# A change to a kernel

A Trainium2 kernel in raw Bass. Each change is traced through the code before it is run; then its result is given, and at the end why.

## The inputs

From the reference program:

~~~python
kernel_name = 'mk_gnn_ffn_d1_gnn_r8_d09e81'
~~~

The reference program's inputs, by name, type and shape:

~~~text
x: float32 [384, 1024]
src: int32 [6144]
dst: int32 [6144]
edge_type_5: int32 [6144]
L0_gnn_edge_type_weights: float32 [4]
L0_gnn_wq: float32 [1024, 1024]
L0_gnn_bq: float32 [1024]
L0_gnn_wk: float32 [1024, 1024]
L0_gnn_bk: float32 [1024]
L0_gnn_wv: float32 [1024, 1024]
L0_gnn_bv: float32 [1024]
L0_gnn_wiq: float32 [1024, 1024]
L0_gnn_biq: float32 [1024]
L0_gnn_wik: float32 [1024, 1024]
L0_gnn_bik: float32 [1024]
L0_gnn_wiv: float32 [1024, 1024]
L0_gnn_biv: float32 [1024]
L0_gnn_wo: float32 [1024, 1024]
L0_gnn_bo: float32 [1024]
L0_ffn_ln_g: float32 [1024]
L0_ffn_ln_b: float32 [1024]
L0_ffn_router_w: float32 [1024, 8]
L0_ffn_eg: float32 [8, 1024]
L0_ffn_eb: float32 [8, 1024]
L0_ffn_W1: float32 [8, 1024, 512]
L0_ffn_b1: float32 [8, 512]
L0_ffn_W2: float32 [8, 1024, 512]
L0_ffn_b2: float32 [8, 512]
L0_ffn_Wo: float32 [8, 512, 1024]
L0_ffn_bo: float32 [8, 1024]
~~~

## The kernel

This version passes the check below. Parts that the changes do not touch are left out, as marked.

~~~python
from contextlib import ExitStack, contextmanager
import numpy as np
import concourse.bass as bass
from concourse import mybir
from concourse.alu_op_type import AluOpType as ALU
F32 = mybir.dt.float32
F32R = mybir.dt.float32r
F16 = mybir.dt.float16
BF16 = mybir.dt.bfloat16
I32 = mybir.dt.int32
U32 = mybir.dt.uint32
ACT = mybir.ActivationFunctionType
AX = mybir.AxisListType.X
P = 128
N = 384
NT = N // P
D = 1024
KT = D // P
HEADS = 16
HD = D // HEADS
EDGES = 6144
EG = EDGES // P
NE = 8
HF = 512
HT = HF // P
EPS = 1e-5
NEG = -1e30
BIG = 3.0e38
CK = 4
CW = 512
CE = CK * CW
GNN_CHUNKS = 7 * 4
EXP_CHUNKS = 6
CAP = P
WIN = 2
PIECE = 12
def expert_order():
    order = []
    for e in range(NE + 1):
        if e < NE:
            order += [(e, 0), (e, 1), (e, 2), (e, 3)]
        if e > 0:
            order += [(e - 1, 4), (e - 1, 5)]
    return order
EXPERT_ORDER = expert_order()
LO_ON_POOL = (1, 4)
CHUNKS = GNN_CHUNKS + len(EXPERT_ORDER)
SLOT = [c % 3 for c in range(GNN_CHUNKS - 1)] + [4] + [(3, 0, 1, 2, 4)[j % 5] for j in range(len(EXPERT_ORDER))]
RAW = [c % 3 if c < 27 else (c - 27) % 5 for c in range(CHUNKS)]
FIRST = GNN_CHUNKS + 5
LAST = (NE - 2, NE - 1)
POOL_LO = {c for c in range(FIRST, CHUNKS - 3) if (c - FIRST) % 6 in LO_ON_POOL} | {CHUNKS - 2}
def nth(c):
    return sum(1 for k in range(c + 1) if (k in POOL_LO) == (c in POOL_LO))
def before(c):
    return max((p + 1 for p in range(c) if SLOT[p] == SLOT[c]), default=0)
def raw_before(c):
    return max((p for p in range(c) if RAW[p] == RAW[c]), default=None)
def raw_loads(c):
    return sum(1 for p in range(c + 1) if RAW[p] == RAW[c])
def gnn_ffn(nc, x, src, dst, ety, srcb, dstb, ew, wg, bcols, bo, lng, lnb, rw, egc, ebc, wf, b1, b2, be, out):
    ctx = ExitStack()
    with ctx:
        def sem(name):
            return ctx.enter_context(nc.semaphore(name))
        def psum(name, shape, dt=F32):
            return ctx.enter_context(nc.psum_tensor(name, shape, dt))
        def sb(stack, name, shape, dt):
            return stack.enter_context(nc.sbuf_tensor(name, shape, dt))
        raw = sb(ctx, "raw", [P, 3, CE], F32)
        hi = [sb(ctx, f"hi{s}", [P, CE], F32R) for s in range(3)]
        lo = [sb(ctx, f"lo{s}", [P, CE], F32R) for s in range(3)]
        ident = sb(ctx, "ident", [P, P], F32)
        small = sb(ctx, "small", [P, 70], F32)
        gbias = sb(ctx, "gbias", [P, 6, KT], F32)
        gnn = ExitStack()
        with gnn:
            xt_hi = sb(gnn, "xt_hi", [P, KT, N], F32R)
            xt_lo = sb(gnn, "xt_lo", [P, KT, N], F32R)
            t_hi = sb(gnn, "t_hi", [P, KT, N], F32R)
            t_lo = sb(gnn, "t_lo", [P, KT, N], F32R)
            v_hi = sb(gnn, "v_hi", [P, NT, D], F32R)
            v_lo = sb(gnn, "v_lo", [P, NT, D], F32R)
            mask8 = sb(gnn, "mask8", [P, NT, N], F32)
            with ExitStack() as early:
                xin = sb(early, "xin", [P, NT, D], F32)
                src_i = sb(early, "src_i", [P, 2, PIECE * P], I32)
                dst_i = sb(early, "dst_i", [P, 2, PIECE * P], I32)
                keyb = sb(early, "keyb", [P, PIECE * P], F32)
                eqt = sb(early, "eqt", [P, 2, WIN * P], F32)
            k_hi = sb(gnn, "k_hi", [P, KT, N], F32R)
            k_lo = sb(gnn, "k_lo", [P, KT, N], F32R)
            pr = sb(gnn, "pr", [P, 2, NT, N], F32)
            at_hi = sb(gnn, "at_hi", [P, 2, NT, N], F32R)
            at_lo = sb(gnn, "at_lo", [P, 2, NT, N], F32R)
            cols = sb(gnn, "cols", [P, 3, EG], I32)
            colf = sb(gnn, "colf", [P, 6, EG], F32)
            wterm = sb(gnn, "wterm", [P, 4, EG], F32)
            bits = sb(gnn, "bits", [P, 2, EG], I32)
            dump = sb(gnn, "dump", [P, EG], F32)
            later = sb(gnn, "later", [P, WIN * P], F32)
            ewb = sb(gnn, "ewb", [P, 4, 4], F32)
        q_hi, q_lo = xt_hi, xt_lo
        with ExitStack() as ffn:
            xres = sb(ffn, "xres", [P, NT, D], F32)
            lngb = sb(ffn, "lngb", [P, D], F32)
            lnbb = sb(ffn, "lnbb", [P, D], F32)
            bob = sb(ffn, "bob", [P, D], F32)
            with ExitStack() as last:
                yg = sb(last, "yg", [P, 2 * NT, D], F32)
            xg = sb(ffn, "xg", [P, 2, D], F32)
            xg_hi = sb(ffn, "xg_hi", [P, 2, KT, P], F32R)
            xg_lo = sb(ffn, "xg_lo", [P, 2, KT, P], F32R)
            hi.append(sb(ffn, "hi3", [P, CE], F32R))
            lo.append(sb(ffn, "lo3", [P, CE], F32R))
            with ExitStack() as over:
                over_wo_hi, over_wo_lo = sb(over, "over_wo_hi", [P, CE], F32R), sb(over, "over_wo_lo", [P, CE], F32R)
            raws = [raw[:, j, :] for j in range(3)] + [sb(ffn, f"raw{s}", [P, CE], F32)[:, :] for s in (3, 4)]
            hi += [sb(ffn, "hi4", [P, CE], F32R), over_wo_hi]
            lo += [sb(ffn, "lo4", [P, CE], F32R), over_wo_lo]
            with ExitStack() as rowbuild:
                brow_f = sb(rowbuild, "brow_f", [48, 2 * D], F32)
# ... lines 123 to 153 left out
        zbuf = nc.dram_tensor("z_rows", (N, D), F32, kind="Internal").ap()
        ybuf = nc.dram_tensor("y_rows", (LAST[0] * CAP, D), F32, kind="Internal").ap()
        mbuf = nc.dram_tensor("mask_rows", (N * N + WIN * P, 1), F32, kind="Internal").ap()
        mask_rows = mbuf[0:N * N, :].rearrange("(t p j) o -> p t (j o)", t=NT, p=P)
        ps = psum("ps", [P, 8, CW])
        B = [ps[:, i, :] for i in range(8)]
        raw_ready = [sem(f"raw_ready{s}") for s in range(5)]
        hi_done, lo_done, chunk_used = sem("hi_done"), sem("lo_done"), sem("chunk_used")
        pool_lo_done = sem("pool_lo_done")
        x_in = [sem(f"x_in{t}") for t in range(NT)]
        edges_in, bias_in, keys_in = sem("edges_in"), sem("bias_in"), [sem("keys_in0"), sem("keys_in1")]
# ... lines 165 to 199 left out
        def f0(e):
            return GNN_CHUNKS + 6 * e - 2
        def up_chunks(e):
            return f0(e) + (2 if e == 0 else 0)
# ... lines 204 to 211 left out
        HALVES = [(m, h) for m in range(6) for h in range(2)]
        NAMES = ["v1", "v2", "k1", "k2", "q1", "q2"]
        GATHERS = [(0, 0), (0, 1), (1, 0), (1, 1), (2, 0), (2, 1)]
        YG_SLOT = [0, 2, 4, 1, 3, 5]
        last_rows = raws[RAW[71]][:, 0:2 * NT * P].rearrange("p (e t s) -> p e t s", e=2, t=NT)
        last_slots = hi[SLOT[71]][:, D:D + 2 * NT * P].rearrange("p (e t s) -> p e t s", e=2, t=NT)
        y_hi = [hi[SLOT[c]][:, 0:D] for c in (71, 72)]
        y_lo = [lo[SLOT[c]][:, 0:D] for c in (71, 72)]
        slot_gate = r3[:, 7, 0:2]
        lg, eq, ranked, oh1, gates, oh2, pos, tmp, posm, over_gate = (r8[:, j, :, :] for j in range(10))
        SUM_BANKS = [(0, 1), (5, 6), (2, 7)]
        def banks(group):
            return B[0:4] if group % 2 == 0 else B[4:8]
        def f32(ap):
            return ap.bitcast(F32)
        def wait_lo(engine, c):
            engine.wait_ge(pool_lo_done if c in POOL_LO else lo_done, nth(c))
        @contextmanager
        def crowded(engine, at_end=None):
            engine.wait_ge(most_ready, 1)
            tokens = engine.value_load(most[0:1, 0:1])
            with engine.If(tokens > CAP):
                with engine.Fori(0, NE) as e:
                    yield e
                if at_end is not None:
                    engine.wait_ge(*at_end)
        block = ctx.enter_context(nc.Block())
        @block.sync
        def _(sp):
# ... lines 241 to 243 left out
            def load(c):
                if raw_before(c) is not None:
                    wait_lo(sp, raw_before(c))
                srcw = wg[c] if c < GNN_CHUNKS else wf[EXPERT_ORDER[c - GNN_CHUNKS][0], EXPERT_ORDER[c - GNN_CHUNKS][1]]
                sp.dma_start(raws[RAW[c]], srcw).then_inc(raw_ready[RAW[c]], 16)
            for c in range(30):
                load(c)
# ... lines 251 to 265 left out
            for c in (30, 31):
                load(c)
            for t in range(NT):
                sp.wait_ge(z_ready, t + 1)
                sp.dma_start(zbuf[t * P:(t + 1) * P, :], xf[:, t, :]).then_inc(z_stored, 16)
                load(32 + t)
            def y_store(e, par):
                sp.wait_ge(y_ready, e + 1)
                sp.dma_start(ybuf[e * CAP:(e + 1) * CAP, :], y[:, par, :]).then_inc(y_stored[par], 16)
            stores = 0
            for c in range(35, CHUNKS):
                if stores < LAST[0] and c == min(f0(stores + 2) + 8, CHUNKS - 1):
                    y_store(stores, stores % 2)
                    stores += 1
                load(c)
            with crowded(sp, at_end=(over_added, NE * (NT - 1))) as e:
                sp.wait_ge(over_expert, e + 1)
                sp.wait_ge(over_sel, e + 1)
                for j in range(EXP_CHUNKS):
                    if j >= 3:
                        sp.wait_ge(over_w_lo, e * EXP_CHUNKS + (j - 2))
                    sp.dma_start(raws[j % 3], wf[bass.ds(e, 1), j].rearrange("o p c -> (o p) c")).then_inc(over_raw[j % 3], 16)
                for j, a in enumerate((egc, ebc)):
                    sp.dma_start(over_cols[:, j, :], a[:, bass.ds(e, 1), :].rearrange("p o k -> p (o k)")).then_inc(over_cols_in, 16)
                for t in range(1, NT):
                    if t > 1:
                        sp.wait_ge(over_turned, e * (NT - 1) + (t - 1))
                    sp.dma_start(xg[:, 1, :], zbuf[t * P:(t + 1) * P, :]).then_inc(over_z_in, 16)
            for n in range(2 * NT):
                rows, cut = slice(n % NT * P, (n % NT + 1) * P), slice(n // NT * CW, (n // NT + 1) * CW)
                sp.wait_ge(out_ready, n + 1)
                sp.dma_start(out[rows, cut], xres[:, n % NT, cut]).then_inc(stored, 16)
            sp.wait_ge(stored, 16 * 2 * NT)
        @block.gpsimd
        def _(pool):
            chain = [0]
            def link(ins):
                chain[0] += 1
                ins.then_inc(pool_chain, 1)
                pool.wait_ge(pool_chain, chain[0])
            pool.memset(halfneg, -0.5).then_inc(consts_ready, 1)
            link(pool.memset(ident[:, :], 0.0))
            pool.affine_select(out=ident[:, :], in_=ident[:, :], compare_op=ALU.not_equal, fill=1.0, base=0,
                               pattern=[[-1, P]], channel_multiplier=1).then_inc(consts_ready, 1)
            link(pool.memset(later[:, :], 1.0))
            pool.affine_select(out=later[:, :], in_=later[:, :], compare_op=ALU.is_gt, fill=0.0, base=0,
                               pattern=[[1, WIN * P]], channel_multiplier=-1).then_inc(consts_ready, 1)
            pool.iota(dump[:, :].rearrange("p (g w) -> p g w", w=WIN), pattern=[[0, EG // WIN], [P, WIN]], base=N * N, channel_multiplier=1,
                      allow_small_or_imprecise_dtypes=True).then_inc(consts_ready, 1)
            for t in range(NT):
                pool.wait_ge(stats_ready, t + 1)
                link(pool.tensor_scalar(rs[:, t:t + 1], mv[:, t, 1:2], EPS, None, ALU.add))
                pool.tensor_tensor(rs[:, 3 + t:4 + t], rs[:, t:t + 1], halfneg, ALU.pow).then_inc(rstd_ready, 1)
            link(pool.memset(mask8[:, :, :], NEG))
            for t in range(NT):
                pool.affine_select(out=mask8[:, t, t * P:(t + 1) * P], in_=mask8[:, t, t * P:(t + 1) * P], compare_op=ALU.not_equal,
                                   fill=0.0, base=0, pattern=[[-1, P]], channel_multiplier=1).then_inc(base_filled, 1)
            pool.wait_ge(base_stored, 16)
            for g in range(EG):
                pool.wait_ge(places_ready, g // PIECE + 1)
                if g and g % WIN == 0:
                    pool.wait_ge(scattered, 16 * g)
                pool.indirect_dma_start(out=mbuf[:, :], out_offset=bass.IndirectOffsetOnAxis(ap=bits[:, 1, g:g + 1], axis=0),
                                        in_=colf[:, 5, g:g + 1], in_offset=None).then_inc(scattered, 16)
            pool.wait_ge(scattered, 16 * EG)
            pool.dma_start(mask8[:, :, :], mask_rows).then_inc(mask_in, 16)
            for h in range(HEADS):
                pool.wait_ge(first_inverse, h + 1)
                pool.tensor_scalar(pr[:, h % 2, 0, :], pr[:, h % 2, 0, :], rinv[:, h % 2, 0:1], None,
                                   ALU.mult).then_inc(first_normalised, 1)
            pool.wait_ge(o_ready, HEADS)
            pool.memset(brow_f[:, :], 0.0).then_inc(rows_in, 1)
            link(pool.memset(sels[:, :], 0.0))
            for base in (0, -32):
                link(pool.affine_select(out=sels[:, :], in_=sels[:, :], compare_op=ALU.not_equal, fill=1.0, base=base,
                                        pattern=[[-1, NE]], channel_multiplier=1))
            pool.memset(ones16[:, :], 1.0).then_inc(ffn_consts, 1)
            link(pool.memset(later16[:, :], 1.0))
            pool.affine_select(out=later16[:, :], in_=later16[:, :], compare_op=ALU.is_gt, fill=0.0, base=0,
                               pattern=[[1, P]], channel_multiplier=-1).then_inc(ffn_consts, 1)
            pool.iota(slots16[:, :], pattern=[[1, P]], base=0, channel_multiplier=0,
                      allow_small_or_imprecise_dtypes=True).then_inc(ffn_consts, 1)
            pool.iota(tok16[:, :], pattern=[[P, NT]], base=0, channel_multiplier=1,
                      allow_small_or_imprecise_dtypes=True).then_inc(ffn_consts, 1)
            pool.iota(r8[:, 10, :, :], pattern=[[0, NT], [-1, NE]], base=NE, channel_multiplier=0,
                      allow_small_or_imprecise_dtypes=True).then_inc(ffn_consts, 1)
            pool.iota(r8[:, 11, :, :], pattern=[[0, NT], [CAP, NE]], base=0, channel_multiplier=0,
                      allow_small_or_imprecise_dtypes=True).then_inc(ffn_consts, 1)
            pool.wait_ge(resid_in, 16 * 6)
            for t in range(NT):
                pool.tensor_tensor(xres[:, t, :], xres[:, t, :], bob[:, :], ALU.add).then_inc(resid_ready, 1)
            for t in range(NT):
                for n in range(2):
                    pool.wait_ge(var_ready, 2 * t + n + 1)
                    pool.tensor_tensor(fr[:, t, 4 + 2 * n:5 + 2 * n], fr[:, t, n:n + 1], halfneg, ALU.pow).then_inc(fr_ready, 1)
            def split_lo(c):
                pool.wait_ge(hi_done, c + 1)
                pool.tensor_tensor(lo[SLOT[c]][:, :], raws[RAW[c]], f32(hi[SLOT[c]][:, :]), ALU.subtract).then_inc(pool_lo_done, 1)
            def gather_rows(n):
                t, j = GATHERS[n]
                pool.indirect_dma_start(out=yg[:, YG_SLOT[n], :], out_offset=None, in_=ybuf[:, :],
                                        in_offset=bass.IndirectOffsetOnAxis(ap=rows_u[:, j, t:t + 1], axis=0)).then_inc(y_rows_in[j][t], 16)
            def gather_tokens(e, par):
                pool.indirect_dma_start(out=xg[:, par, :], out_offset=None, in_=zbuf[:, :],
                                        in_offset=bass.IndirectOffsetOnAxis(ap=slot_tok[:, e:e + 1], axis=0)).then_inc(gathered[par], 16)
            def select(e, slot):
                pool.tensor_copy(selx[:, slot, :], sels[:, e:e + 1].to_broadcast([48, P])).then_inc(sel_set, 1)
            pool.wait_ge(z_stored, 16 * NT)
            pool.wait_ge(tok_ready, 1)
            gather_tokens(0, 0)
            gather_tokens(1, 1)
            select(0, 0)
            select(1, 1)
            pool.wait_ge(tok_ready, 2)
            select(2, 2)
            for e in range(NE):
                if e < NE - 2:
                    pool.wait_ge(xg_lo_done, 2 * e + 2)
                    gather_tokens(e + 2, e % 2)
                if e == NE - 1:
                    pool.wait_ge(rows_u_ready, 1)
                    pool.wait_ge(y_stored[0], 16 * 3)
                    pool.wait_ge(y_stored[1], 16 * 3)
                    for n in range(3):
                        gather_rows(n)
                for c in range(f0(e) + 3, min(f0(e) + 9, CHUNKS)):
                    if c in POOL_LO:
                        split_lo(c)
                if e == NE - 1:
                    pool.wait_ge(chunk_used, up_chunks(e) + 4)
                    for n in range(3, 6):
                        gather_rows(n)
                    for n in (4, 5):
                        t, j = GATHERS[n]
                        pool.wait_ge(rows_scaled, n - 3)
                        ins = pool.tensor_tensor(xres[:, t, :], xres[:, t, :], yg[:, YG_SLOT[n], :], ALU.add)
                        if n == 4:
                            link(ins)
                    ins.then_inc(tile_added, 1)
                if 1 <= e < NE - 2:
                    pool.wait_ge(chunk_used, f0(e) + 5)
                    select(e + 2, (e + 2) % 3)
        @block.scalar
        def _(act):
            for j, a in enumerate((src, dst, ety)):
                act.dma_start(cols[:, j, :], a).then_inc(edges_in, 16)
            act.dma_start(gbias[:, :, :], bcols).then_inc(bias_in, 16)
            act.dma_start(ewb[:, 0, :], ew.partition_broadcast(P)).then_inc(bias_in, 16)
            def keys(q):
                if q >= 2:
                    act.wait_ge(places_ready, q - 1)
                for a, b in ((src_i, srcb), (dst_i, dstb)):
                    act.dma_start(a[:, q % 2, :], b[q * PIECE * P:(q + 1) * PIECE * P].partition_broadcast(P)).then_inc(keys_in[q % 2], 16)
            def split_hi(c):
                act.wait_ge(raw_ready[RAW[c]], 16 * raw_loads(c))
                if before(c):
                    act.wait_ge(chunk_used, before(c))
                act.activation(hi[SLOT[c]][:, :], raws[RAW[c]], ACT.Copy).then_inc(hi_done, 1)
            chain = [0]
            def link(ins):
                chain[0] += 1
                ins.then_inc(act_chain, 1)
                act.wait_ge(act_chain, chain[0])
            for t in range(NT):
                if t == 1:
                    split_hi(0)
                act.wait_ge(x_turned, t + 1)
                for half in range(2):
                    act.activation(xt_hi[:, 4 * half:4 * half + 4, t * P:(t + 1) * P],
                                   B[2 * t + half][:, :].rearrange("p (k n) -> p k n", k=4), ACT.Copy).then_inc(x_hi, 1)
            split_hi(1)
            def evac(i):
                m, h = HALVES[i]
                group = i
                act.wait_ge(chunk_used, 2 * i + 2)
                if NAMES[m] == "v2":
                    for t in range(NT):
                        act.activation(v_hi[:, t, h * CW:(h + 1) * CW], banks(group)[t][:, :], ACT.Copy).then_inc(bank_hi, 1)
                    return
                to = {"v1": t_hi, "k1": t_hi, "q1": t_hi, "k2": k_hi, "q2": q_hi}[NAMES[m]]
                for b in range(4):
                    o = 4 * h + b
                    act.activation(to[:, o, :], banks(group)[b][:, 0:N], ACT.Identity,
                                   bias=gbias[:, m, o:o + 1]).then_inc(bank_hi, 1)
            for i in range(12):
                split_hi(2 * i + 2)
                split_hi(2 * i + 3)
                if i == 0:
                    act.wait_ge(bias_in, 32)
                    link(act.activation(ewb[:, 1, :], ewb[:, 0, :], ACT.Abs))
                    link(act.activation(ewb[:, 1, :], ewb[:, 1, :], ACT.Exp, scale=-1.0))
                    act.activation(ewb[:, 1, :], ewb[:, 1, :], ACT.Ln, bias=1.0).then_inc(types_ready, 1)
                if i < 4:
                    keys(i)
                evac(i)
            def exps(h):
                for i in range(NT):
                    act.wait_ge(score_max, NT * h + i + 1)
                    act.activation(pr[:, h % 2, i, :], pr[:, h % 2, i, :], ACT.Exp, scale=-1.0,
                                   bias=negmax[:, h % 2, i:i + 1], accum_out=rsum[:, h % 2, i:i + 1]).then_inc(exp_done, 1)
# ... lines 466 to 493 left out
            def scale_tokens(e, par):
                for a in range(2):
                    act.wait_ge(xg_turned, 2 * e + a + 1)
                    for k in range(4 * a, 4 * a + 4):
                        ins = act.activation(xg[:, par, k * P:(k + 1) * P], B[5 + a][:, (k % 4) * P:(k % 4 + 1) * P],
                                             ACT.Identity, scale=egb[:, 0, e, k:k + 1], bias=egb[:, 1, e, k:k + 1])
                    ins.then_inc(xg_scaled, 1)
                    act.wait_ge(xg_scaled, 2 * e + a + 1)
                    act.activation(xg_hi[:, par, 4 * a:4 * a + 4, :].rearrange("p k n -> p (k n)"), xg[:, par, a * CW:(a + 1) * CW],
                                   ACT.Copy).then_inc(xg_hi_done, 1)
            def sigmoid(e):
                act.wait_ge(x2_clipped, e + 1)
                act.activation(sg[:, :], x2c[:, :], ACT.Sigmoid).then_inc(sig_done, 1)
            def turned_hi(e, par):
                act.wait_ge(h_turned, e + 1)
                act.activation(ht_hi[:, par, :, :].rearrange("p k n -> p (k n)"), B[2], ACT.Copy).then_inc(ht_hi_done, 1)
            scale_tokens(0, 0)
            for e in range(NE):
                nxt = [k if FIRST <= k < CHUNKS else None for k in range(f0(e) + 3, f0(e) + 9)]
                if e:
                    turned_hi(e - 1, (e - 1) % 2)
# ... lines 515 to 541 left out
            with crowded(act) as e:
                act.wait_ge(over_expert, e + 1)
                for j in range(EXP_CHUNKS):
                    act.wait_ge(over_raw[j % 3], e * 32 + 16 * (j // 3 + 1))
                    act.activation(hi[j][:, :], raws[j % 3], ACT.Copy).then_inc(over_w_hi, 1)
                act.wait_ge(over_cols_in, e * 32 + 32)
                for t in range(1, NT):
# ... lines 549 to 561 left out
        def _(dve):
            chain = [0]
            def link(ins):
                chain[0] += 1
                ins.then_inc(dve_chain, 1)
                dve.wait_ge(dve_chain, chain[0])
            def split_lo(c):
                dve.wait_ge(hi_done, c + 1)
                dve.tensor_tensor(lo[SLOT[c]][:, :], raws[RAW[c]], f32(hi[SLOT[c]][:, :]), ALU.subtract).then_inc(lo_done, 1)
            def x_stats(t):
                dve.wait_ge(x_in[t], 16)
                for half in range(2):
                    link(dve.bn_stats(stat[:, t, 6 * half:6 * half + 6], xin[:, t, half * CW:(half + 1) * CW]))
                dve.bn_aggr(mv[:, t, :], stat[:, t, :]).then_inc(stats_ready, 1)
            def x_norm(t):
                dve.wait_ge(rstd_ready, t + 1)
                dve.tensor_scalar(xin[:, t, :], xin[:, t, :], mv[:, t, 0:1], rs[:, 3 + t:4 + t], ALU.subtract, ALU.mult).then_inc(normed, 1)
            def x_rest(t):
                for half in range(2):
                    dve.wait_ge(x_hi, 2 * t + half + 1)
                    cut = (slice(None), slice(4 * half, 4 * half + 4), slice(t * P, (t + 1) * P))
                    dve.tensor_tensor(xt_lo[cut], B[2 * t + half][:, :].rearrange("p (k n) -> p k n", k=4),
                                      f32(xt_hi[cut]), ALU.subtract).then_inc(x_lo, 1)
            x_stats(0)
            x_stats(1)
# ... lines 587 to 591 left out
            x_rest(1)
            split_lo(0)
            x_rest(2)
            split_lo(1)
            def evac(i):
                m, h = HALVES[i]
                group = i
                n0 = sum(NT if NAMES[HALVES[j][0]] == "v2" else 4 for j in range(i))
                if NAMES[m] == "v2":
                    for t in range(NT):
                        dve.wait_ge(bank_hi, n0 + t + 1)
                        cut = (slice(None), t, slice(h * CW, (h + 1) * CW))
                        ins = dve.tensor_tensor(v_lo[cut], banks(group)[t][:, :], f32(v_hi[cut]), ALU.subtract)
                    ins.then_inc(group_evacuated, 1)
                    return
                th, tl = {"v1": (t_hi, t_lo), "k1": (t_hi, t_lo), "q1": (t_hi, t_lo), "k2": (k_hi, k_lo),
                          "q2": (q_hi, q_lo)}[NAMES[m]]
                for b in range(4):
                    o = 4 * h + b
                    dve.wait_ge(bank_hi, n0 + b + 1)
                    ins = dve.scalar_tensor_tensor(out=tl[:, o, :], in0=banks(group)[b][:, 0:N], scalar=gbias[:, m, o:o + 1],
                                                   in1=f32(th[:, o, :]), op0=ALU.add, op1=ALU.subtract)
                ins.then_inc(group_evacuated, 1)
            def edge_columns():
# ... lines 616 to 619 left out
                dve.wait_ge(consts_ready, 4)
                link(dve.tensor_tensor(colf[:, 4, :], dump[:, :], colf[:, 2, :], ALU.subtract))
                dve.wait_ge(types_ready, 1)
                link(dve.tensor_scalar(ewb[:, 3, :], ewb[:, 0, :], 0.0, None, ALU.max))
# ... lines 624 to 654 left out
            for i in range(12):
                split_lo(2 * i + 2)
                split_lo(2 * i + 3)
                if i == 0:
                    edge_columns()
# ... lines 660 to 663 left out
            def maxima(h):
                if h >= 2:
                    dve.wait_ge(p_turned, NT * (h - 1))
                for i in range(NT):
                    dve.wait_ge(score_ready, NT * h + i + 1)
                    dve.tensor_tensor_reduce(out=pr[:, h % 2, i, :], in0=B[i][:, 0:N], in1=mask8[:, i, :],
                                             scale=-SCALE8, scalar=BIG, op0=ALU.add, op1=ALU.min,
                                             accum_out=negmax[:, h % 2, i:i + 1]).then_inc(score_max, 1)
            def normalise(h):
                dve.wait_ge(exp_done, NT * (h + 1))
                link(dve.reciprocal(rinv[:, h % 2, 1:NT], rsum[:, h % 2, 1:NT]))
                for i in range(1, NT):
                    dve.tensor_scalar(pr[:, h % 2, i, :], pr[:, h % 2, i, :], rinv[:, h % 2, i:i + 1], None,
                                      ALU.mult).then_inc(normalised, 1)
            def inverse(h):
                dve.wait_ge(exp_done, NT * h + 1)
                dve.reciprocal(rinv[:, h % 2, 0:1], rsum[:, h % 2, 0:1]).then_inc(first_inverse, 1)
# ... lines 681 to 683 left out
            for h in range(HEADS + 2):
                if h + 1 < HEADS:
                    maxima(h + 1)
                if h >= 2:
                    o, rows = h - 2, slice(HD * (h % 2), HD * (h % 2) + HD)
                    dve.wait_ge(o_hi_done, o + 1)
                    dve.scalar_tensor_tensor(out=t_lo[rows, o // 2, :], in0=B[6 + h % 2][rows, 0:N],
                                             scalar=gbias[rows, 1, o // 2:o // 2 + 1], in1=f32(t_hi[rows, o // 2, :]),
                                             op0=ALU.add, op1=ALU.subtract).then_inc(o_lo_done, 1)
                if h == 3:
                    split_lo(26)
                if h < HEADS:
                    for j in range(NT):
                        if j == NT - 1 and h + 1 < HEADS:
                            inverse(h + 1)
                        dve.wait_ge(at_hi_done, NT * h + j + 1)
                        dve.tensor_tensor(at_lo[:, h % 2, j, :], B[3 + j][:, 0:N], f32(at_hi[:, h % 2, j, :]),
                                          ALU.subtract).then_inc(at_lo_done, 1)
                if h + 1 < HEADS:
                    normalise(h + 1)
            split_lo(27)
            split_lo(28)
            dve.wait_ge(ffn_in, 16 * 9)
            link(dve.tensor_copy(brow[:, :], brow_f[:, :]))
            dve.tensor_tensor(brow[32:48, :], brow_f[32:48, :], f32(brow[32:48, :]), ALU.subtract).then_inc(rows_ready, 1)
            dve.wait_ge(rows_ready, 1)
            dve.wait_ge(resid_ready, NT)
            def both_stats(src, stat, to):
                for h in range(2):
                    ins = dve.bn_stats(stat[:, h, :], src[:, h * CW:(h + 1) * CW])
                link(ins)
                link(dve.bn_aggr(to, stat.rearrange("p a b -> p (a b)")))
            for t in range(NT):
# ... lines 717 to 728 left out
                link(dve.scalar_tensor_tensor(out=xf[:, t, :], in0=xres[:, t, :], scalar=mean, in1=lngb[:, :],
                                              op0=ALU.subtract, op1=ALU.mult))
                dve.wait_ge(fr_ready, 2 * t + 1)
                dve.scalar_tensor_tensor(out=xf[:, t, :], in0=xf[:, t, :], scalar=fr[:, t, 4:5], in1=lnbb[:, :],
# ... lines 733 to 736 left out
                if t > 0:
                    split_lo(28 + t)
                dve.wait_ge(fr_ready, 2 * t + 2)
                dve.wait_ge(xf_turned, 2 * t + 2)
                dve.tensor_scalar(xf[:, t, :], xf[:, t, :], fmv[:, t, 2:3], fr[:, t, 6:7], ALU.subtract, ALU.mult).then_inc(z_ready, 1)
            order, first_row = r8[:, 10, :, :], r8[:, 11, :, :]
            m1, m2, mx = r3[:, 0, :], r3[:, 1, :], r3[:, 2, :]
            def wide(v):
                return v.unsqueeze(2).to_broadcast([P, NT, NE])
            def largest(values, top, onehot):
                link(dve.tensor_reduce(top, values, AX, ALU.max))
                link(dve.tensor_tensor(eq, values, wide(top), ALU.is_equal))
                link(dve.tensor_tensor(ranked, eq, order, ALU.mult))
                link(dve.tensor_reduce(mx, ranked, AX, ALU.max))
                link(dve.tensor_tensor(onehot, ranked, wide(mx), ALU.is_equal))
            dve.wait_ge(ffn_consts, 6)
            dve.wait_ge(logits_ready, NT)
            link(dve.tensor_copy(lg, B[0][:, 0:NT * NE].rearrange("p (t e) -> p t e", t=NT)))
            largest(lg, m1, oh1)
            link(dve.scalar_tensor_tensor(out=gates, in0=oh1, scalar=NEG, in1=lg, op0=ALU.mult, op1=ALU.add))
            largest(gates, m2, oh2)
            dve.tensor_tensor(sel16[:, :, :], oh1, oh2, ALU.add).then_inc(sel_ready, 1)
            dve.tensor_tensor(r3[:, 7, :], m1, m2, ALU.subtract).then_inc(gap_ready, 1)
            dve.wait_ge(sel_ready, 1)
            link(dve.tensor_scalar(tmp, sel16[:, :, :], -1024.0, 1024.0, ALU.mult, ALU.add))
            dve.wait_ge(pos_ready, 1)
            link(dve.tensor_copy(pos, B[3][:, 0:NT * NE].rearrange("p (t e) -> p t e", t=NT)))
            link(dve.tensor_tensor(posm, pos, tmp, ALU.add))
            for e in range(NE):
                for t in range(NT):
                    ins = dve.tensor_scalar(slot_oh[:, e, t, :], slots16[:, :], posm[:, t, e:e + 1], None, ALU.is_equal)
                ins.then_inc(slot_oh_ready, 1)
                if e == 1:
                    dve.wait_ge(tok_summed, 2)
                    dve.tensor_copy(slot_tok[:, 0:2], B[2][:, 0:2]).then_inc(tok_ready, 1)
            early = (slice(None), slice(None), slice(0, LAST[0]))
            for j, oh in enumerate((oh1, oh2)):
                link(dve.tensor_tensor(tmp[early], oh[early], pos[early], ALU.mult))
                link(dve.tensor_reduce(r3[:, 5, :], tmp[early], AX, ALU.add))
                link(dve.tensor_tensor(tmp[early], oh[early], first_row[early], ALU.mult))
                link(dve.tensor_reduce(r3[:, 6, :], tmp[early], AX, ALU.add))
                link(dve.scalar_tensor_tensor(out=r3[:, 3 + j, :], in0=r3[:, 5, :], scalar=float(CAP - 1),
                                              in1=r3[:, 6, :], op0=ALU.min, op1=ALU.add))
            dve.tensor_copy(rows_u[:, :, :], r3[:, 3:5, :]).then_inc(rows_u_ready, 1)
            dve.wait_ge(gates_ready, 1)
            link(dve.tensor_tensor(over_gate, oh1, wide(r3[:, 8, :]), ALU.mult))
            link(dve.tensor_tensor(tmp, oh2, wide(r3[:, 9, :]), ALU.mult))
            link(dve.tensor_tensor(tmp, tmp, over_gate, ALU.add))
            link(dve.scalar_tensor_tensor(out=over_gate, in0=pos, scalar=float(CAP), in1=tmp, op0=ALU.is_ge, op1=ALU.mult))
            link(dve.scalar_tensor_tensor(out=gates, in0=pos, scalar=float(CAP), in1=tmp, op0=ALU.is_lt, op1=ALU.mult))
            for j, oh in enumerate((oh1, oh2)):
                link(dve.tensor_tensor(tmp[early], oh[early], gates[early], ALU.mult))
                link(dve.tensor_reduce(r3[:, 8 + j, :], tmp[early], AX, ALU.add))
            link(dve.tensor_reduce(r3[:, 2, 0:1], B[3][:, NT * NE:(NT + 1) * NE], AX, ALU.max))
            dve.tensor_copy(most[:, :], r3[:, 2, 0:1]).then_inc(most_ready, 1)
            dve.wait_ge(tok_summed, NE)
            dve.tensor_copy(slot_tok[:, 2:NE], B[7][:, 2:NE]).then_inc(tok_ready, 1)
            def tokens_lo(e, par):
                for a in range(2):
                    half = slice(4 * a, 4 * a + 4)
                    dve.wait_ge(xg_hi_done, 2 * e + a + 1)
                    dve.tensor_tensor(xg_lo[:, par, half, :].rearrange("p k n -> p (k n)"), xg[:, par, a * CW:(a + 1) * CW],
                                      f32(xg_hi[:, par, half, :]).rearrange("p k n -> p (k n)"), ALU.subtract).then_inc(xg_lo_done, 1)
            def hidden_lo(e, par):
                dve.wait_ge(ht_hi_done, e + 1)
                dve.tensor_tensor(ht_lo[:, par, :, :].rearrange("p k n -> p (k n)"), B[2],
                                  f32(ht_hi[:, par, :, :]).rearrange("p k n -> p (k n)"), ALU.subtract).then_inc(ht_lo_done, 1)
            def store_y(e, par):
                dve.wait_ge(chunk_used, f0(e + 1) + 6 if e < NE - 1 else CHUNKS)
                if e >= 2:
                    dve.wait_ge(y_stored[par], 16 * (e // 2))
                dve.tensor_scalar(y[:, par, :].rearrange("p (a n) -> p a n", a=2), ps[:, 3:5, :], 10000.0, -10000.0,
                                  ALU.min, ALU.max).then_inc(y_ready, 1)
            tokens_lo(0, 0)
            split_lo(31)
            split_lo(32)
            for e in range(NE):
                nxt = [k if FIRST <= k < CHUNKS and k not in POOL_LO else None for k in range(f0(e) + 3, f0(e) + 9)]
                if e:
                    hidden_lo(e - 1, (e - 1) % 2)
                if e >= 2:
                    store_y(e - 2, e % 2)
                if nxt[0]:
                    split_lo(nxt[0])
                if e == NE - 1:
                    dve.wait_ge(lo_done, nth(71))
                    for j in range(2):
                        for t in range(NT):
                            ins = dve.tensor_scalar(last_rows[:, j, t, :], slots16[:, :], posm[:, t, LAST[j]:LAST[j] + 1], None, ALU.is_equal)
                    ins.then_inc(last_oh, 1)
                if nxt[1]:
                    split_lo(nxt[1])
                dve.wait_ge(chunk_used, up_chunks(e) + 2)
                if e:
                    dve.wait_ge(h_ready, e)
                dve.tensor_scalar(x2c[:, :], B[1], 20.0, -20.0, ALU.min, ALU.max).then_inc(x2_clipped, 1)
                if nxt[2]:
                    split_lo(nxt[2])
                dve.wait_ge(sig_done, e + 1)
                link(dve.tensor_tensor(sg[:, :], x2c[:, :], sg[:, :], ALU.mult))
                if e + 1 < NE:
                    tokens_lo(e + 1, (e + 1) % 2)
                dve.wait_ge(chunk_used, up_chunks(e) + 4)
                if e:
                    dve.wait_ge(h_turned, e)
                link(dve.tensor_tensor(hh[:, :], B[0], sg[:, :], ALU.mult))
                dve.tensor_scalar(hh[:, :], hh[:, :], 10000.0, -10000.0, ALU.min, ALU.max).then_inc(h_ready, 1)
                for k in nxt[3:6]:
                    if k:
                        split_lo(k)
            def add_rows(n):
                t, j = GATHERS[n]
                dve.wait_ge(y_rows_in[j][t], 16)
                link(dve.scalar_tensor_tensor(out=xres[:, t, :], in0=yg[:, YG_SLOT[n], :], scalar=r3[:, 8 + j, t:t + 1],
                                              in1=xres[:, t, :], op0=ALU.mult, op1=ALU.add))
            def y_rest(e, cut):
                dve.scalar_tensor_tensor(out=y_lo[e][:, cut], in0=y[:, e, cut], scalar=slot_gate[:, e:e + 1], in1=f32(y_hi[e][:, cut]),
                                         op0=ALU.mult, op1=ALU.subtract).then_inc(y_lo_done, 1)
            hidden_lo(NE - 1, (NE - 1) % 2)
            store_y(NE - 2, (NE - 2) % 2)
            dve.wait_ge(last_oh_turned, 1)
            dve.tensor_copy(slot_gate, B[7][:, 0:2]).then_inc(slot_gates, 1)
            for n in range(3):
                add_rows(n)
            dve.wait_ge(y_hi_done, 1)
            y_rest(0, slice(0, D))
            add_rows(3)
            dve.wait_ge(chunk_used, CHUNKS)
            halves = [slice(0, CW), slice(CW, D)]
            for half in range(2):
                dve.tensor_scalar(y[:, 1, halves[half]], B[3 + half], 10000.0, -10000.0, ALU.min, ALU.max).then_inc(y_half, 1)
            for half in range(2):
                dve.wait_ge(y_hi_done, 2 + half)
                y_rest(1, halves[half])
            for half in range(2):
                for t in range(NT):
                    dve.wait_ge(last_summed, NT * half + t + 1)
                    if t == NT - 1:
                        dve.wait_ge(tile_added, 1)
                    dve.tensor_tensor(xres[:, t, halves[half]], xres[:, t, halves[half]], B[SUM_BANKS[t][half]],
                                      ALU.add).then_inc(out_ready, 1)
            dve.wait_ge(out_ready, 2 * NT)
            with crowded(dve) as e:
                dve.tensor_copy(fr[:, :, 7:8], over_gate[:, :, bass.ds(e, 1)])
                dve.tensor_copy(selx[:, 0, :], sels[:, bass.ds(e, 1)].to_broadcast([48, P])).then_inc(over_sel, 1)
                dve.wait_ge(over_sel, e + 1)
                for j in range(EXP_CHUNKS):
                    dve.wait_ge(over_w_hi, e * EXP_CHUNKS + (j + 1))
                    dve.tensor_tensor(lo[j][:, :], raws[j % 3], f32(hi[j][:, :]), ALU.subtract).then_inc(over_w_lo, 1)
                for t in range(1, NT):
                    step = e * (NT - 1) + t
                    dve.wait_ge(over_hi, step)
                    dve.tensor_tensor(xg_lo[:, 0, :, :].rearrange("p k n -> p (k n)"), xg[:, 0, :],
                                      f32(xg_hi[:, 0, :, :]).rearrange("p k n -> p (k n)"), ALU.subtract).then_inc(over_lo, 1)
                    dve.wait_ge(over_up, step)
                    dve.tensor_scalar(x2c[:, :], B[1], 20.0, -20.0, ALU.min, ALU.max).then_inc(over_clipped, 1)
# ... lines 893 to 899 left out
                    dve.tensor_tensor(ht_lo[:, 0, :, :].rearrange("p k n -> p (k n)"), B[2],
                                      f32(ht_hi[:, 0, :, :]).rearrange("p k n -> p (k n)"), ALU.subtract).then_inc(over_h_lo, 1)
                    dve.wait_ge(over_down, step)
                    dve.tensor_scalar(y[:, 0, :].rearrange("p (a n) -> p a n", a=2), ps[:, 3:5, :], 10000.0, -10000.0,
# ... lines 904 to 909 left out
        def _(pe):
            def three(o, a, b, first, last):
                for n, (s, m) in enumerate(((0, 0), (0, 1), (1, 0))):
                    ins = pe.matmul(o, a[s], b[m], start=first and n == 0, stop=last and n == 2)
                return ins
            pe.wait_ge(consts_ready, 2)
# ... lines 916 to 920 left out
            def weight(c, k, cut=slice(0, CW)):
                w = slice(k * CW + cut.start, k * CW + cut.stop)
                return hi[SLOT[c]][:, w], lo[SLOT[c]][:, w]
            def half(i):
                m, h = HALVES[i]
# ... lines 926 to 946 left out
            def scores(h):
                rows = slice(HD * (h % 2), HD * (h % 2) + HD)
                for i in range(NT):
                    if h > 0:
                        pe.wait_ge(score_max, 3 * (h - 1) + i + 1)
                    tok = slice(i * P, (i + 1) * P)
                    three(B[i][:, 0:N], (q_hi[rows, h // 2, tok], q_lo[rows, h // 2, tok]),
                          (k_hi[rows, h // 2, :], k_lo[rows, h // 2, :]), True, True).then_inc(score_ready, 1)
            def turn(h):
                pe.wait_ge(first_normalised, h + 1)
                pe.wait_ge(normalised, (NT - 1) * (h + 1))
                for j in range(NT):
                    if h > 0:
                        pe.wait_ge(at_lo_done, 3 * (h - 1) + j + 1)
                    for i in range(NT):
                        ins = pe.transpose(B[3 + j][:, i * P:(i + 1) * P], pr[:, h % 2, i, j * P:(j + 1) * P], ident[:, :])
                    ins.then_inc(p_turned, 1)
            def attend(h):
                if h >= 2:
                    pe.wait_ge(o_lo_done, h - 1)
                pair = slice((h // 2) * P, (h // 2 + 1) * P)
                for j in range(NT):
                    pe.wait_ge(at_lo_done, 3 * h + j + 1)
                    ins = three(B[6 + h % 2][:, 0:N], (v_hi[:, j, pair], v_lo[:, j, pair]),
                                (at_hi[:, h % 2, j, :], at_lo[:, h % 2, j, :]), j == 0, j == NT - 1)
                ins.then_inc(o_ready, 1)
# ... lines 973 to 986 left out
            def router(t):
                pe.wait_ge(xf_ready, t + 1)
                for k in range(KT):
                    if t and k % 4 == 0:
                        pe.wait_ge(xft_ready, 2 * (t - 1) + k // 4 + 1)
                    ins = pe.transpose(B[6 + k // 4][:, (k % 4) * P:(k % 4 + 1) * P], xf[:, t, k * P:(k + 1) * P], ident[:, :])
                    if k % 4 == 3:
                        ins.then_inc(xf_turned, 1)
                    if t == NT - 1 and k == 0:
                        ins.then_inc(chunk_used, 1)
                for k in range(KT):
# ... lines 998 to 1000 left out
            for t in range(NT):
                tok = slice(t * P, (t + 1) * P)
                for h in range(2):
                    for k in range(KT):
                        if t == 0:
                            wait_lo(pe, 24 + 2 * h + k // CK)
                            if h == 0:
                                pe.wait_ge(o_lo_done, 2 * k + 2)
                        elif k == 6 and h == 1:
                            router(t - 1)
                        ins = three(B[2 * t + h], (t_hi[:, k, tok], t_lo[:, k, tok]), weight(24 + 2 * h + k // CK, k % CK),
                                    k == 0, k == KT - 1)
                        if t == NT - 1 and (h, k) in ((0, CK), (1, 0), (1, CK - 1)):
                            ins.then_inc(chunk_used, 1)
                    ins.then_inc(proj_ready, 1)
# ... lines 1016 to 1031 left out
            def turn_tokens(e, par):
                pe.wait_ge(gathered[par], 16 * (e // 2 + 1))
                if e:
                    pe.wait_ge(xg_scaled, 2 * e)
                for k in range(KT):
                    ins = pe.transpose(B[5 + k // 4][:, (k % 4) * P:(k % 4 + 1) * P], xg[:, par, k * P:(k + 1) * P], ident[:, :])
                    if k % 4 == 3:
                        ins.then_inc(xg_turned, 1)
            def up(bank, e, par, c, cols):
                pe.matmul(bank, selx[0:40, e % 3, :], brow[0:40, cols], start=True, stop=False)
                for part in range(2):
                    wait_lo(pe, c + part)
                    pe.wait_ge(xg_lo_done, 2 * e + part + 1)
                    for kk in range(CK):
                        k = CK * part + kk
                        ins = three(bank, (xg_hi[:, par, k, :], xg_lo[:, par, k, :]), weight(c + part, kk), False, k == KT - 1)
                    ins.then_inc(chunk_used, 1)
            def down(e, par, c):
                pe.wait_ge(ht_lo_done, e + 1)
                if e:
                    pe.wait_ge(y_ready, e)
                for part in range(2):
                    cols = slice(D + part * CW, D + (part + 1) * CW)
                    pe.matmul(B[3 + part], selx[0:40, e % 3, :], brow[0:40, cols], start=True, stop=False)
                for part in range(2):
                    wait_lo(pe, c + part)
                    for k in range(HT):
                        ins = three(B[3 + part], (ht_hi[:, par, k, :], ht_lo[:, par, k, :]), weight(c + part, k), False, k == HT - 1)
                    ins.then_inc(chunk_used, 1)
            def turn_hidden(e):
                pe.wait_ge(h_ready, e + 1)
                if e:
                    pe.wait_ge(ht_lo_done, e)
                for k in range(HT):
                    ins = pe.transpose(B[2][:, k * P:(k + 1) * P], hh[:, k * P:(k + 1) * P], ident[:, :])
                ins.then_inc(h_turned, 1)
# ... lines 1068 to 1092 left out
            ins.then_inc(last_oh_turned, 1)
            down(NE - 1, 1, CHUNKS - 2)
            def add_last(j, halves, first):
                for half in halves:
                    if j == 1:
                        pe.wait_ge(y_lo_done, 2 + half)
                    for t in range(NT):
                        for part in (y_hi, y_lo):
                            ins = pe.matmul(B[SUM_BANKS[t][half]], last_slots[:, j, t, :], part[j][:, half * CW:(half + 1) * CW],
                                            start=first and part is y_hi, stop=not first and part is y_lo)
                        if not first:
                            ins.then_inc(last_summed, 1)
# ... lines 1105 to 1109 left out
            def over_sum(bank, act_hi, act_lo, tiles, chunk0, bias_cols):
                pe.matmul(bank, selx[0:40, 0, :], brow[0:40, bias_cols], start=True, stop=False)
                for k in range(tiles):
                    s, w = chunk0 + k // CK, slice(k % CK * CW, (k % CK + 1) * CW)
                    ins = three(bank, (act_hi[:, 0, k, :], act_lo[:, 0, k, :]), (hi[s][:, w], lo[s][:, w]), False, k == tiles - 1)
                return ins
            pe.wait_ge(out_ready, 2 * NT)
# ... lines 1117 to 1140 left out
_INS = ["x", "src", "dst", "ety", "srcb", "dstb", "ew", "wg", "bcols", "bo", "lng", "lnb", "rw", "egc", "ebc", "wf", "b1", "b2", "be"]
# ... lines 1142 to 1145 left out
    def chunks(w):
        n = w.shape[1] // CW
        return w.reshape(-1, CK, P, n, CW).transpose(3, 0, 2, 1, 4).reshape(n, -1, P, CE)
# ... lines 1149 to 1152 left out
    def edge(a):
        return c(a.reshape(EG, P).T)
# ... lines 1155 to 1163 left out
def kernel(**inputs):
    import concourse.bacc as bacc
    from concourse.bass_utils import run_bass_kernel_spmd
    nc = bacc.Bacc("TRN2", target_bir_lowering=False, num_devices=1)
    arrays = layouts(inputs)
    args = [nc.dram_tensor(f"in_{n}", arrays[n].shape, mybir.dt.from_np(arrays[n].dtype), kind="ExternalInput").ap() for n in _INS]
    out = nc.dram_tensor("out_0", (N, D), F32, kind="ExternalOutput").ap()
    gnn_ffn(nc, *args, out)
    r = run_bass_kernel_spmd(nc, [{f"in_{n}": arrays[n] for n in _INS}], core_ids=[0])
    return r.results[0]["out_0"]
~~~

## The check

Each version is built for the chip and then run in the instruction-level simulator with its race detector on. The run must end, and the outputs must be finite and agree with the reference within bounds. A version can fail by a data race, a semaphore race, a deadlock, NaN or inf, wrong values, a read of memory that it has not written, or a refusal by the build. The simulator fills memory that was never written with NaN and refuses most reads of bytes that still belong to an earlier tile. The race detector takes semaphore waits and drains, with what follows from them, as order. Queue order serves between TensorE's matmuls and transposes, except in the row-tile case below; on another engine it does not order a compute instruction's write after an earlier compute instruction's read, whatever the distance. It also counts as data races, when nothing orders them, two engines on one PSUM bank and 32-partition quadrant, reads included; two matmuls from different row tiles of one tiling mode into one bank and quadrant; and two Pool instructions in which different Q7 cores both read or both write the same 16 partitions, the cores being counted from each operand's start partition. A wait on an engine's compute instruction covers its earlier compute instructions. Most reads of SBUF or PSUM bytes last written under another tensor's name are refused, padding included.

## Change 1, to the kernel above

~~~diff
--- before.py
+++ after.py
@@ -49,7 +49,7 @@
 RAW = [c % 3 if c < 27 else (c - 27) % 5 for c in range(CHUNKS)]
 FIRST = GNN_CHUNKS + 5
 LAST = (NE - 2, NE - 1)
-POOL_LO = {c for c in range(FIRST, CHUNKS - 3) if (c - FIRST) % 6 in LO_ON_POOL} | {CHUNKS - 2}
+POOL_LO = {c for c in range(FIRST, CHUNKS - 3) if (c - FIRST) % 6 in LO_ON_POOL} | {FIRST - 2, FIRST - 1, CHUNKS - 2}
 def nth(c):
     return sum(1 for k in range(c + 1) if (k in POOL_LO) == (c in POOL_LO))
 def before(c):
@@ -333,6 +333,9 @@
                 pool.wait_ge(first_inverse, h + 1)
                 pool.tensor_scalar(pr[:, h % 2, 0, :], pr[:, h % 2, 0, :], rinv[:, h % 2, 0:1], None,
                                    ALU.mult).then_inc(first_normalised, 1)
+            def split_lo(c):
+                pool.wait_ge(hi_done, c + 1)
+                pool.tensor_tensor(lo[SLOT[c]][:, :], raws[RAW[c]], f32(hi[SLOT[c]][:, :]), ALU.subtract).then_inc(pool_lo_done, 1)
             pool.wait_ge(o_ready, HEADS)
             pool.memset(brow_f[:, :], 0.0).then_inc(rows_in, 1)
             link(pool.memset(sels[:, :], 0.0))
@@ -358,9 +361,8 @@
                 for n in range(2):
                     pool.wait_ge(var_ready, 2 * t + n + 1)
                     pool.tensor_tensor(fr[:, t, 4 + 2 * n:5 + 2 * n], fr[:, t, n:n + 1], halfneg, ALU.pow).then_inc(fr_ready, 1)
-            def split_lo(c):
-                pool.wait_ge(hi_done, c + 1)
-                pool.tensor_tensor(lo[SLOT[c]][:, :], raws[RAW[c]], f32(hi[SLOT[c]][:, :]), ALU.subtract).then_inc(pool_lo_done, 1)
+                if t > 0:
+                    split_lo(FIRST - NT + t)
             def gather_rows(n):
                 t, j = GATHERS[n]
                 pool.indirect_dma_start(out=yg[:, YG_SLOT[n], :], out_offset=None, in_=ybuf[:, :],
@@ -808,8 +810,6 @@
                 dve.tensor_scalar(y[:, par, :].rearrange("p (a n) -> p a n", a=2), ps[:, 3:5, :], 10000.0, -10000.0,
                                   ALU.min, ALU.max).then_inc(y_ready, 1)
             tokens_lo(0, 0)
-            split_lo(31)
-            split_lo(32)
             for e in range(NE):
                 nxt = [k if FIRST <= k < CHUNKS and k not in POOL_LO else None for k in range(f0(e) + 3, f0(e) + 9)]
                 if e:
~~~

### Trace

1. The hunks, in order.
 - `POOL_LO` gains `FIRST - 2, FIRST - 1`. `FIRST` = 28+5 = 33, so chunks 31 and 32 move to `pool_lo_done`.
 - Pool's `split_lo` is now defined before the `o_ready` wait.
 - Inside the Pool `fr` loop, `if t > 0: split_lo(FIRST - NT + t)` replaces the old definition. It touches `lo[SLOT]`, `raws[RAW]`, `hi_done` and `pool_lo_done`.
 - VectorE loses `split_lo(31)` and `split_lo(32)` after `tokens_lo(0, 0)`.

2. Which chunks does Pool split? t=1 gives 33-3+1 = 31 and t=2 gives 32. Each is done once, and the VectorE loop's remaining calls have `FIRST <= k`, so none is doubled or lost. VectorE's `split_lo(28 + t)` covers only 29 and 30.

3. Do the counts follow? `nth(31)`=1, `nth(32)`=2, and 34 becomes 3. Pool issues 31, 32, 34, 37, ..., 70, then 74, which is ascending. VectorE goes 30 then 33, and `nth` drops by two there. `wait_lo` and `dve.wait_ge(lo_done, nth(71))` both take the number from `nth`; 71 is not Pool's, since (71-33)%6 = 2. The counts agree.

4. Slots. `SLOT[31]`=2, last used by 26, so `before`=27. `SLOT[32]`=4, last used by 27, so `before`=28. Could Pool overwrite `lo[2]` while TensorE still reads chunk 26? `act.wait_ge(chunk_used, before(c))` precedes the ACTIVATE that raises `hi_done`, and Pool waits `hi_done, c + 1`. The chain closes it, for `lo[4]` too. The older VectorE write lies behind TensorE's `wait_lo`.

5. Raw buffers. `RAW[31]`=4 and `RAW[32]`=0. The DMA's arrival reaches Pool through ScalarE's `raw_ready` wait. The refills are chunks 36 and 37: `load(36)` does `wait_lo(sp, 31)`, now `pool_lo_done` >= 1, and `load(37)` waits for 2. ScalarE's read sits behind `hi_done`, so it is covered as well.

6. Operands. The subtract is SBUF to SBUF, F32 in and F32R out, from partition 0 on 128 partitions, the form Pool already runs for 34. No PSUM is involved, which matters because the Trainium skill's GPSIMD page gives that engine no PSUM access. Each Q7 core keeps its own 16 partitions, so neighbouring `pow` instructions bring no cross-core sharing.

7. Can `split_lo(31)` block the loop? Pool has then given `fr_ready` 4 and still owes 5 and 6. It needs `hi_done` 32, so `split_hi(31)` needs `chunk_used` 27. The three projection increments at t=2 sit at (h,k) = (0,4), (1,0), (1,3), giving 25, 26, 27. The router's increment makes 28. (1,3) comes before `router(1)` at (1,6), and `router(0)` needs only `fr_ready` 1. So 27 arrives with no help from `fr_ready` 5. `load(31)` stands before the `z_ready` loop, and `raw_before(31)` is None.

8. The remaining question is ScalarE's queue order. If `split_hi(31)` stood behind the copies of the third router tile, they would need `router(2)`, hence `xf_ready` 3, hence `fr_ready` 5, which Pool holds behind `split_lo(31)`: a cycle. The lines that place it (466 to 493) are left out. The printed facts allow it earlier: 27 is signalled on the exact last matmul of chunk 26, ahead of `router(1)`. This stays an open risk, not a found fault.

9. `split_lo(32)` follows `fr_ready` 6. `split_hi(32)` needs `chunk_used` 28, at the first transpose of `router(2)`, which needs `fr_ready` 5, already given. `load(32)` needs `z_ready` 1, from `fr_ready` 2 and `xf_turned` 2, and `wait_lo(sp, 27)` on VectorE. ScalarE's later `nxt` starts at 33, so 32 lies before `scale_tokens(0, 0)`, and no printed line makes it need the gathers. That wait can be met.

10. Waits lost on VectorE: `hi_done` 32 and 33. `tokens_lo(0, 0)` waits `xg_hi_done` 2, raised by ScalarE behind those splits, so earlier ScalarE work stays ordered. TensorE's `up` for expert 0 now gets 31 through `pool_lo_done`.

11. Gathers now come after the splits. `z_stored` 48 depends on `load(33)` and `load(34)`, which wait for `lo` 28 and 29 on VectorE; neither needs Pool's gather.

12. Weighed: data order and counts close. The riskiest new access is Pool's write of `lo[4]`, closed by `pool.wait_ge(hi_done, c + 1)` behind `chunk_used` 28. Only ScalarE's unseen order could bring a deadlock. The forecast is a pass, with that reservation.

Verdict before the run: it passes the check (chance of passing: 64 in 100).

### Result

The version failed with a data race.

~~~text
RaceCondition: Single-core race (core 0)
READ(raw4) without proper synchronization with prior op WRITE(raw4) that updates raw_ready4 to 32, but this READ only waited on raw_ready4 >= 16. The prior op is SDMA packets on HWDGE queue of SP (qSPDynamicHW) engines 0,1,2,3,4,5,6,7,8,9,10,11,12,13,14,15 (#58 on engine 0).
Prior Instruction I-149 :  SP DMACopy wait:S[pool_lo_done]>=1 out=[dt.float32@raw4_set:[[2048, 128], [1, 2048]]] in=[dt.float32@in_wf_set+1048576:[[2048, 128], [1, 2048]]] queue=qSPDynamicHW mode=Copy oob_is_err=True cce_op=AluOpType.bypass single_packet=False ant_dge_precooked=True  update:S[raw_ready4]+=16
Current Instruction I-662 :  PL TensorTensor wait:S[hi_done]>=32 out=[dt.float32r@lo2_set:[[2048, 128], [1, 2048]]] in=[dt.float32@raw4_set:[[2048, 128], [1, 2048]], dt.float32@hi2_set:[[2048, 128], [1, 2048]]] op=AluOpType.subtract  update:S[pool_lo_done]++1
~~~

## Trying a fix

I-662 is Pool's `split_lo(31)`: `hi_done` >= 32, out `lo2`, in `raw4`. I-149 is `load(36)`, the second load of `raw4`, raising `raw_ready4` to 32 behind `pool_lo_done` >= 1. Only a completed `split_lo(31)` supplies that 1, so I-662 is a second one. Pool's expert loop starts at `f0(0) + 3` = 29 and, for `e` = 0, takes every `c` of 29 to 34 in `POOL_LO`. The change's `FIRST - 2, FIRST - 1` put 31 and 32 there, although the `fr` loop already splits them. Step 2 checked only VectorE's bound. The repeats also add two increments to `pool_lo_done`. A repair must keep that loop from chunks below `FIRST`, as `FIRST <= k` does on VectorE and ScalarE; both must stay in `POOL_LO` for `nth`.

~~~diff
--- before.py
+++ after.py
@@ -391,5 +391,5 @@
                     for n in range(3):
                         gather_rows(n)
-                for c in range(f0(e) + 3, min(f0(e) + 9, CHUNKS)):
+                for c in range(max(f0(e) + 3, FIRST), min(f0(e) + 9, CHUNKS)):
                     if c in POOL_LO:
                         split_lo(c)
~~~

For `e` = 0 the range becomes 33 to 34, so Pool splits only 34 there; later ranges start at 35 or above and keep their chunks. `pool_lo_done` then counts 31, 32, 34 as 1, 2, 3, agreeing with `nth`. Reaching the second split shows that both early splits had passed their `hi_done` waits, so the cycle feared in step 8 did not close. The remaining risk is a left-out line that relied on VectorE's removed splits for order. Chance of passing: 86 in 100.

The patched version passed the check.

The run confirms the cure: with `max(f0(e) + 3, FIRST)` the first trip leaves out 31 and 32, and the version, not run on a chip, passes. The bound adds no wait and gives up neither an overlap nor any part of the change; the early splits of 31 and 32 stay on Pool. It also bears out that no left-out line relied on VectorE's removed splits in a way the check catches.

## Why change 1 failed

A refill that waits for one reader of a buffer is safe only if no later reader still wants the old bytes; a reader of the new bytes must wait for the refill to land. Before the change the lowest member of `POOL_LO` was 34, which kept Pool's loop off chunks below `FIRST` although its range starts at 29.

A chip could be harmed: by the Trainium skill's DMA page only the full count shows landed data, so the second split can mix in chunk 36's bytes. The extra counts also meet `nth(34)` = 3 before chunk 34's split.

The trace in hindsight. Step 2 went wrong: "Each is done once, and the VectorE loop's remaining calls have `FIRST <= k`, so none is doubled or lost." Pool's loop filters by `if c in POOL_LO` alone; evaluating `range(29, 35)` at e = 0 would have shown the repeats.

Step 3 carries the error on: "Pool issues 31, 32, 34, 37" is really 31, 32, 31, 32, 34, so the count runs two ahead of `nth` from 34 on. Step 5 reasons correctly about the first splits and even names `load(36)` waiting for 1, one half of the race. Step 12's "data order and counts close" falls with steps 2 and 3; the access at fault was a read of a raw buffer, not the write of `lo[4]` that it calls riskiest.

Step 11 slips without effect: the third `zbuf` store is issued before `load(34)`, so `z_stored` 48 depends on `load(32)` and `load(33)`, which wait for `lo` 27 and 28.

The deadlock left open in step 8 did not appear: the patched version keeps the same splits in the `fr` loop and passes.

To carry over. When a set that selects work gains members and a new call site handles them, run every existing loop that filters on that set over its real range. A guard in one engine's loop does not show that the other engine's loop has it.
